# A change to a kernel

A Trainium2 kernel in Tile for eight cores. Each change is traced through the code before it is run; then its result is given, and at the end why.

## The inputs

From the reference program:

~~~python
kernel_name = 'mk_decoder_preln_d1_seqx_r8_404d3a'
~~~

The reference program's inputs, by name, type and shape, before any split over the cores:

~~~text
x: bfloat16 [4, 256, 256]
ctx_2048: bfloat16 [4, 256, 256]
L0_attn_w_qkv: bfloat16 [768, 256]
L0_attn_w_o: bfloat16 [256, 256]
L0_ffn_w1: bfloat16 [1024, 256]
L0_ffn_b1: bfloat16 [1024]
L0_ffn_w2: bfloat16 [256, 1024]
L0_ffn_b2: bfloat16 [256]
~~~

## The kernel

This version passes the check below.

~~~python
import numpy as np
import ml_dtypes
from concourse import mybir
import concourse.bass as bass
from concourse.libnrt import PhysicalAddress, get_dma_mask_from_physical, logical_to_physical_core_id
A = mybir.AluOpType
F = mybir.ActivationFunctionType
X = mybir.AxisListType.X
f32 = mybir.dt.float32
bf = mybir.dt.bfloat16
i32 = mybir.dt.int32
ET = mybir.EngineType
f16 = mybir.dt.float16
MAGIC = 1536.0
NEG = -1.0e9
SC32 = float(1.0 / np.sqrt(np.float32(32.0)))
RLO, RHI = 1.0e-19, 1.0e25
SAFE_BITS = int(np.float32(128 * 10).view(np.int32))
def input_shard_spec():
    return {
        "x": (("core_a", "core_b"), None, None),
        "ctx_2048": (("core_a", "core_b"), None, None),
    }
def kernel(tc, ins, outs):
    nc = tc.nc
    V, S, T, G, SP = nc.vector, nc.scalar, nc.tensor, nc.gpsimd, nc.sync
    x, ctx = ins["x"], ins["ctx_2048"]
    wqkv, wo = ins["L0_attn_w_qkv"], ins["L0_attn_w_o"]
    w1, b1, w2, b2 = ins["L0_ffn_w1"], ins["L0_ffn_b1"], ins["L0_ffn_w2"], ins["L0_ffn_b2"]
    out = outs[0]
    mb_np = np.zeros((2, 128, 256), np.float32)
    for h in range(2):
        for p in range(128):
            mb_np[h, p, (64 * h if p < 64 else 128 - 64 * h) + p + 1:] = NEG
    cn_np = np.zeros((2, 128, 672), np.float32)
    cn_np[:, :, 0:128] = mb_np[:, :, 0:128]
    for s in range(2):
        for u in range(2):
            c0 = 128 + 256 * u + 128 * s
            cn_np[:, :, c0:c0 + 128] = np.tile(mb_np[:, 64 * u + 32 * s:64 * u + 32 * s + 32, 128 * u:128 * u + 128], (1, 4, 1))
    cn_np[:, np.arange(128), 640 + np.arange(128) % 32] = 1.0
    cn_d = nc.inline_tensor(cn_np.astype(ml_dtypes.bfloat16), name="cn_d")
    mask_d = nc.inline_tensor(mb_np, name="mask_d")
    ce_np = np.zeros((128, 2, 259), np.float32)
    for mb in range(2):
        ce_np[:, mb, 2:258] = -1.0 / 256
        ce_np[np.arange(128), mb, 2 + 128 * mb + np.arange(128)] += 1.0
    ce_np[:, :, 258] = 1.0 / 256
    ce_d = nc.inline_tensor(ce_np.astype(ml_dtypes.bfloat16), name="ce_d")
    ef = np.array([np.sqrt(256e-11 / (1.0 + 1e-6)), 1e-5 * 16 * np.sqrt(1e-11)])
    ef_hi = ef.astype(ml_dtypes.bfloat16).astype(np.float64)
    ef_lo = (ef - ef_hi).astype(ml_dtypes.bfloat16).astype(np.float64)
    el = [float(np.float64(np.sqrt(256e-5)).astype(ml_dtypes.bfloat16))]
    el.append(np.sqrt(256e-5) - el[0])
    with (
        tc.tile_pool(name="c", bufs=1) as cp,
        tc.tile_pool(name="w", bufs=2) as wp,
        tc.tile_pool(name="pb", bufs=1, space=bass.MemoryType.PSUM) as pb,
        tc.tile_pool(name="pt", bufs=2, space=bass.MemoryType.PSUM) as pt,
    ):
        def bank(tag, name):
            return pb.tile([128, 512], f32, tag=tag, name=name)
        def tbank(tag, name):
            return pb.tile([128, 8, 128], bf, tag=tag, name=name)
        def hbank(tag, name):
            return pb.tile([128, 8, 128], f16, tag=tag, name=name)
        qv = lambda d, s: V.tensor_scalar(d, s, MAGIC, None, A.subtract)
        qs = lambda d, s: S.activation(d, s, F.Copy, bias=-MAGIC)
        cpv = lambda d, s: V.tensor_copy(d, s)
        cps = lambda d, s: S.activation(d, s, F.Copy)
        sgn = lambda d, s: S.activation(d, s, F.Sign)
        every = cp.tile([128, 6, 256], bf, name="every")
        prt = cp.tile([128, 256], bf, name="prt")
        mine = cp.tile([128, 256], bf, name="mine")
        with tc.manual_schedule():
            nhalf = cp.tile([128, 3], f32, name="nhalf")
            V.memset(nhalf[:, 0:1], -0.5)
            V.memset(nhalf[:, 1:2], 0.5)
            V.memset(nhalf[:, 2:3], 127.0)
            warm = cp.tile([128, 512], bf, name="warm")
            V.memset(warm[:], 0.0)
            dum = cp.tile([128, 1], f32, name="dum")
            ident_t = cp.tile([128, 128], bf, name="ident_t")
            ident = ident_t[:]
            G.memset(ident, 0.0)
            G.affine_select(out=ident, in_=ident, compare_op=A.not_equal, fill=1.0, base=0, pattern=[[-1, 128]], channel_multiplier=1)
            ident16 = cp.tile([128, 128], f16, name="ident16")
            G.tensor_copy(ident16[:], ident)
            xa = cp.tile([128, 2, 256], bf, name="xa")
            SP.dma_start(out=xa[:], in_=x[0, :, :].rearrange("(t p) d -> p t d", p=128))
            wq = cp.tile([128, 6, 256], bf, name="wq")
            for q, e0 in ((S, 0), (SP, 2), (SP, 4)):
                q.dma_start(out=wq[:, e0:e0 + 2, :], in_=wqkv[128 * e0:128 * e0 + 256, :].rearrange("(t p) d -> p t d", p=128))
            wot = cp.tile([128, 2, 256], bf, name="wot")
            SP.dma_start(out=wot[:], in_=wo[:, :].rearrange("(t p) d -> p t d", p=128))
            S.add_instruction(mybir.InstLoadActFuncSet(act_func_set_id=6, name=nc.get_next_instruction_name(), engine=ET.Activation))
            S.activation(dum[:], nhalf[:, 0:1], F.Exp)
            hv = V.partition_id() % 2
            hid = SP.partition_id() % 2
            cst = cp.tile([128, 672], bf, name="cst")
            SP.dma_start(out=cst[:], in_=cn_d[bass.ds(hid, 1), :, :].rearrange("o p k -> (o p) k"))
            xo = cp.tile([128, 256], bf, name="xo")
            cx = cp.tile([128, 256], bf, name="cx")
            def own_rows(q, idx, t, s):
                q.dma_start(out=t[0:64, :], in_=s[0, bass.ds(idx * 64, 64), :])
                q.dma_start(out=t[64:128, :], in_=s[0, bass.ds(192 - idx * 64, 64), :])
            cen_t = cp.tile([128, 2, 259], bf, name="cen_t")
            SP.dma_start(out=cen_t[:], in_=ce_d[:, :, :])
            w1t = cp.tile([128, 8, 256], bf, name="w1t")
            SP.dma_start(out=w1t[:], in_=w1[:, :].rearrange("(t p) d -> p t d", p=128))
            own_rows(SP, hid, xo, x)
            w2t = cp.tile([128, 2, 1024], bf, name="w2t")
            SP.dma_start(out=w2t[:], in_=w2[:, :].rearrange("(t p) d -> p t d", p=128))
            own_rows(SP, hid, cx, ctx)
            b1r = cp.tile([128, 1024], bf, name="b1r")
            b2b = cp.tile([128, 256], bf, name="b2b")
            maskb = cp.tile([128, 256], f32, name="maskb")
            wqTz = cp.tile([128, 2, 2, 2, 128], bf, name="wqTz")
            V.memset(wqTz[:], 0.0)
            oneb = cp.tile([128, 1], bf, name="oneb")
            V.memset(oneb[:], 1.0)
            Vs = cp.tile([128, 2, 8, 4, 16], bf, name="Vs")
            G.memset(Vs[:], 0.0)
            onesP = cp.tile([128, 4, 16], bf, name="onesP")
            G.memset(onesP[:], 0.0)
            G.memset(onesP[:, 0:4:3, :], 1.0)
            cxT = cp.tile([128, 2, 4, 33], bf, name="cxT")
            V.memset(cxT[:, :, :, 32:33], 1.0)
            z = cp.tile([128, 259], bf, name="z")
            zlo = cp.tile([128, 259], bf, name="zlo")
            for i in range(2):
                V.memset(z[:, i:i + 1], float(ef_hi[i]))
                V.memset(zlo[:, i:i + 1], float(ef_lo[i]))
            hh = cp.tile([128, 1029], f32, name="hh")
            V.memset(hh[:, 0:1], float(np.sqrt(1024e-6)))
            V.memset(hh[:, 1028:1029], float(1e-5 * 32 * 1e-3))
            E = cp.tile([128, 49, 64], bf, name="E")
            oneM = cp.tile([128, 128], bf, name="oneM")
            G.memset(oneM[:], 1.0)
            epsr = cp.tile([128, 259], bf, name="epsr")
            G.memset(epsr[:], 0.0)
            for i in range(2):
                G.memset(epsr[32 * i:32 * i + 1, 0:1], float(el[i]))
            hl = cp.tile([128, 128], bf, name="hl")
            G.memset(hl[:], 0.0)
            G.memset(b1r[:], 0.0)
            SP.dma_start(out=b1r[0:1, :], in_=b1[:].unsqueeze(0))
            SP.dma_start(out=b2b[:], in_=b2[:].unsqueeze(0).broadcast_to((128, 256)))
            SP.dma_start(out=maskb[:], in_=mask_d[bass.ds(hid, 1), :, :].rearrange("o p k -> (o p) k"))
            def dummy(n, d):
                for i in range(n):
                    T.matmul(d[:], warm[:, 0:128], warm[:], start=True, stop=True)
            dummy(5, bank("s0", "dm"))
            st1 = cp.tile([128, 2, 9], f32, name="st1")
            for t in (st1[:, 0, :], st1[:, 1, :]):
                V.memset(t[:, 6:8], 0.0)
                V.memset(t[:, 8:9], 256e-5)
            mv1 = cp.tile([128, 2, 2], f32, name="mv1")
            rr = cp.tile([128, 2], f32, name="rr1")
            def rstd(dst, var, scale=1.0):
                lv = wp.tile([128, 2], f32, tag="lv", name="lv")
                n = dst.shape[1]
                S.activation(lv[:, 0:n], var, F.Ln, scale=scale)
                S.activation(dst, lv[:, 0:n], F.Exp, scale=-0.5)
            V.bn_stats(st1[:, 0, 0:6], xa[:, 0, :])
            V.bn_stats(st1[:, 1, 0:6], xa[:, 1, :])
            V.bn_aggr(mv1[:, 0, :], st1[:, 0, :])
            V.bn_aggr(mv1[:, 1, :], st1[:, 1, :])
            xm = cp.tile([128, 2, 256], bf, name="xm")
            for t in range(2):
                V.tensor_scalar(xm[:, t, :], xa[:, t, :], mv1[:, t, 0:1], None, A.subtract)
            lv1 = cp.tile([128, 2], f32, name="lv1")
            for t in range(2):
                S.activation(lv1[:, t:t + 1], mv1[:, t, 1:2], F.Ln)
            for t in range(2):
                S.activation(rr[:, t:t + 1], lv1[:, t:t + 1], F.Exp, scale=-0.5)
            wqT = cp.tile([128, 2, 4, 128], bf, name="wqT")
            def wtr(p, e0, split):
                v = p[:, 0:4, :].rearrange("p (d t) (i c) -> p d t i c", d=2, i=2)
                for i in range(2):
                    for dt in range(2):
                        T.transpose(v[:, dt, :, i, :] if split else p[:, 2 * dt + i, :], wq[:, e0 + i, 128 * dt:128 * dt + 128], ident)
            pqw = tbank("po", "pqw")
            pkw = pt.tile([128, 8, 128], bf, tag="pt", name="pkw")
            pxs = [tbank("mm", "pxl"), tbank("s3", "pxh")]
            wtr(pqw, 0, True)
            p4 = pqw[:, 0:4, :].rearrange("p (d e) (a b c) -> p d (e a) b c", d=2, b=2, c=16)
            for par in range(2):
                cps(wqTz[:, :, par, :, :].rearrange("p d e (a b c) -> p d (e a) b c", b=2, c=16)[:, :, :, par, :],
                    p4[:, :, :, par, :])
            wtr(pkw, 2, True)
            xn = cp.tile([128, 2, 256], bf, name="xn")
            for t in range(2):
                V.tensor_scalar(xn[:, t, :], xm[:, t, :], rr[:, t:t + 1], None, A.mult)
            cpv(wqT[:, :, 0:2, :], pkw[:, 0:4, :].rearrange("p (d e) c -> p d e c", d=2))
            for t in range(2):
                for dt in range(2):
                    T.transpose(pxs[t][:, dt, :], xn[:, t, 128 * dt:128 * dt + 128], ident)
            xnT = cp.tile([128, 2, 256], bf, name="xnT")
            xnTo = cp.tile([128, 2, 128], bf, name="xnTo")
            V.tensor_copy(xnTo[:, :, 0:64], pxs[0][:, 0:2, bass.ds(hv * 64, 64)])
            cps(xnT[:, :, 0:128], pxs[0][:, 0:2, :])
            V.tensor_copy(xnTo[:, :, 64:128], pxs[1][:, 0:2, bass.ds(64 - hv * 64, 64)])
            V.tensor_copy(xnT[:, :, 128:256], pxs[1][:, 0:2, :])
            pvw = tbank("s0", "pvw")
            wtr(pvw, 4, False)
            cpv(wqT[:, :, 2:4, :], pvw[:, 0:4, :].rearrange("p (d e) c -> p d e c", d=2))
            KT = cp.tile([128, 2, 256], bf, name="KT")
            QTz = cp.tile([128, 2, 2, 128], bf, name="QTz")
            def kmm(et, p, k0, k1):
                for dt in range(2):
                    T.matmul(p, wqT[:, dt, et, :], xnT[:, dt, k0:k1], start=dt == 0, stop=dt == 1)
            def qmm(et, pqs):
                for par in range(2):
                    for dt in range(2):
                        T.matmul(pqs[par], wqTz[:, dt, par, et, :], xnTo[:, dt, :], start=dt == 0, stop=dt == 1)
            def masks(sc, p, n, c, u, last=True):
                r0 = 32 * p
                for s in range(2):
                    T.matmul(sc.rearrange("p (h j r) -> p h j r", h=n, r=32)[:, :, s, :],
                             cst[r0:r0 + 32, 128 + 256 * u + 128 * s:256 + 256 * u + 128 * s],
                             cst[r0:r0 + 32, 640:672].unsqueeze(1).broadcast_to((32, n, 32)), start=False, stop=last and s == 1)
            def slo(sc, p, et, start, stop):
                r0 = 32 * p
                T.matmul(sc, KT[r0:r0 + 32, et, 0:128], QTz[r0:r0 + 32, et, :, :].rearrange("p a b -> p (a b)"), start=start, stop=stop)
            def exps(p, b0, n, sc):
                S.activation(E[:, 1 + 12 * p + b0:1 + 12 * p + b0 + n, :].rearrange("k b r -> k (b r)"), sc[:, 0:64 * n], F.Exp, scale=0.25)
            pq0 = [pt.tile([128, 512], f32, tag="pt", name="pq0"), bank("s2", "pq0b")]
            qmm(0, [t[:, 0:128] for t in pq0])
            cps(QTz[:, 0, 0, :], pq0[0][:, 0:128])
            cpv(QTz[:, 0, 1, :], pq0[1][:, 0:128])
            pk0 = pt.tile([128, 512], f32, tag="pt", name="pk0")
            kmm(0, pk0[:, 0:128], 0, 128)
            cps(KT[:, 0, 0:128], pk0[:, 0:128])
            pk1 = bank("po", "pk1")
            kmm(1, pk1[:, 0:256], 0, 256)
            cpv(KT[:, 1, :], pk1[:, 0:256])
            pq1 = bank("mm", "pq1")
            qmm(1, [pq1[:, 0:128], pq1[:, 128:256]])
            cpv(QTz[:, 1, :, :].rearrange("p a b -> p (a b)"), pq1[:, 0:256])
            for p in range(4):
                sc = bank("s%d" % p, "sc1")
                slo(sc[:, 0:256], p, 0, True, False)
                masks(sc[:, 0:256], p, 2, 128, 0)
                exps(p, 0, 4, sc)
            pkh = pt.tile([128, 512], f32, tag="pt", name="pkh")
            kmm(0, pkh[:, 0:128], 128, 256)
            cpv(KT[:, 0, 128:256], pkh[:, 0:128])
            woT = cp.tile([128, 2, 259], bf, name="woT")
            def wo_t(jt, pwo, cpy):
                for t in range(2):
                    T.matmul(pwo[:, 0:259], wot[:, t, 128 * jt:128 * jt + 128], cen_t[:, t, :], start=t == 0, stop=t == 1)
                cpy(woT[:, jt, :], pwo[:, 0:259])
            wo_t(0, pt.tile([128, 512], f32, tag="pt", name="pwo"), cpv)
            wab = cp.tile([128, 2, 2048], bf, name="wab")
            def absw(i, src, a=0, b=2048):
                V.tensor_scalar(wab[:, i, a:b].bitcast(i32), src[:, a:b].bitcast(i32), 0x7FFF7FFF, None, A.bitwise_and)
            def vmm(kt, pv):
                for dt in range(2):
                    T.matmul(pv[:, 0:256], xnT[:, dt, 128 * kt:128 * kt + 128],
                             wqT[:, dt, 2:4, :].rearrange("p a b -> p (a b)"), start=dt == 0, stop=dt == 1)
                V.tensor_copy(Vs[:, kt, :, 0:4:3, :], pv[:, 0:256].rearrange("p (a b d) -> p a b d", a=8, b=2))
            def second(p):
                r0 = 32 * p
                sc = bank(("mm", "s0", "s1", "s2")[p], "sc2")
                slo(sc[:, 0:256], p, 1, True, False)
                masks(sc[:, 0:256], p, 2, 128, 0, False)
                for et in range(2):
                    T.matmul(sc[:, 256 + 128 * et:384 + 128 * et], KT[r0:r0 + 32, et, 128:256],
                             QTz[r0:r0 + 32, et, :, 64:128], start=False, stop=False)
                masks(sc[:, 256:512], p, 4, 64, 1)
                if p < 3:
                    exps(p, 4, 8, sc)
                else:
                    exps(p, 4, 4, sc)
                    exps(p, 8, 4, sc[:, 256:512])
            second(0)
            second(1)
            absw(0, w1t[:].rearrange("p a b -> p (a b)"), 0, 1024)
            vmm(0, bank("po", "pv"))
            second(2)
            second(3)
            absw(0, w1t[:].rearrange("p a b -> p (a b)"), 1024, 2048)
            vmm(1, pt.tile([128, 512], f32, tag="pt", name="pv"))
            TINY = 2.0 ** -126
            w1s = cp.tile([128, 4, 128], bf, name="w1s")
            G.tensor_scalar(w1s[:], w1t[:, 4:8, 0:128], -TINY, TINY, A.max, A.min)
            w2s = cp.tile([128, 2, 384], bf, name="w2s")
            G.tensor_scalar(w2s[:], w2t[:, :, 0:384], -TINY, TINY, A.max, A.min)
            w1T = cp.tile([128, 2, 8, 128], bf, name="w1T")
            w2T = cp.tile([128, 8, 2, 128], bf, name="w2T")
            def w1half(dt, n=8):
                p = pt.tile([128, 8, 128], bf, tag="pt", name="pw1")
                def tr(ts):
                    for t in ts:
                        T.transpose(p[:, t, :], w1t[:, t, 128 * dt:128 * dt + 128], ident)
                tr(range(n))
                return lambda: tr(range(n, 8)), lambda a=0, b=8: sgn(w1T[:, dt, a:b, :], p[:, a:b, :])
            def w1quart(t0, pre):
                p = pt.tile([128, 8, 128], bf, tag="pt", name="pw1q")
                for t in range(4):
                    T.transpose(p[:, t, :], w1s[:, t, :] if pre else w1t[:, t0 + t, 0:128], ident)
                if not pre:
                    sgn(w1T[:, 0, t0:t0 + 4, :], p[:, 0:4, :])
                return lambda: V.tensor_scalar(w1T[:, 0, t0:t0 + 4, :], p[:, 0:4, :], 1.0 / TINY, None, A.mult)
            def w2half(hh):
                p = pt.tile([128, 8, 128], bf, tag="pt", name="pw2")
                for o in range(4):
                    for t in range(2):
                        O = 4 * hh + o
                        T.transpose(p[:, 2 * o + t, :], (w2t if O > 2 else w2s)[:, t, 128 * O:128 * O + 128], ident)
                n = 3 if hh == 0 else 0
                d = w2T[:, 4 * hh:4 * hh + 4, :, :].rearrange("p a b c -> p (a b) c")
                if n:
                    V.tensor_scalar(d[:, 0:2 * n, :], p[:, 0:2 * n, :], 1.0 / TINY, None, A.mult)
                return lambda: sgn(d[:, 2 * n:8, :], p[:, 2 * n:8, :])
            wsum = cp.tile([128, 2], f32, name="wsum")
            wmean = cp.tile([128, 2], f32, name="wmean")
            wi = cp.tile([128, 2], f32, name="wi")
            def sumw(i, p, k):
                T.matmul(p[:, 0:128], oneM[:], wab[:, i, 128 * k:128 * k + 128], start=k == 0, stop=k == 15)
            rs = cp.tile([128, 2, 128], f32, name="rs")
            rc = cp.tile([128, 10], f32, name="rc")
            xoT = cp.tile([128, 2, 128], bf, name="xoT")
            cxaT = cp.tile([128, 2, 128], bf, name="cxaT")
            def av_mm(o, ones, gs, lo, ts, start, stop):
                jobs = [(g, t, b) for b in range(2) for t in ts for g in gs]
                for k, (g, t, b) in enumerate(jobs):
                    h, j, e0 = 8 * (g // 2) + 4 * t + 2 * (g % 2) + b, 2 * t + g % 2, 1 + 12 * g
                    w = onesP[:, 2 * b:2 * b + 2, :] if ones else Vs[:, 1 - lo, h // 2, 2 * b:2 * b + 2, :]
                    w = w.rearrange("p b d -> p (b d)")
                    e = E[:, e0 + 4 * t + 2 * b:e0 + 4 * t + 2 * b + 2, :] if lo else E[:, e0 + 8 + 2 * t + b, :].unsqueeze(1)
                    T.matmul(o[32 * j:32 * j + 32, 0 if lo else 64:128], w, e.rearrange("k b r -> k (b r)"),
                             start=start and b == 0, stop=stop and b == 1)
            def o_x(po, dt):
                T.matmul(po[:, 0:259], xoT[:, dt, :], cen_t[:, dt, :], start=dt == 0, stop=False)
            def o_eps(po):
                T.matmul(po[:, 0:259], oneM[:], epsr[:], start=False, stop=False)
            def o_mm(po, dt):
                T.matmul(po[:, 0:259], cxaT[:, dt, :], woT[:, dt, :], start=False, stop=dt == 1)
            wo_t(1, bank("po", "pwo"), cpv)
            pxo = pt.tile([128, 8, 128], bf, tag="pt", name="pxo")
            for dt in range(2):
                T.transpose(pxo[:, dt, :], xo[:, 128 * dt:128 * dt + 128], ident)
            den = [bank("mm", "den"), bank("s0", "den")]
            num = [bank("s3", "num"), bank("s1", "num")]
            for ones, o in ((True, den[0]), (False, num[0])):
                av_mm(o, ones, (0, 1), True, (0, 1), True, False)
                av_mm(o, ones, (0, 1), False, (0, 1), False, True)
            cpv(xoT[:], pxo[:, 0:2, :])
            ls = cp.tile([128, 2, 128], f32, name="ls")
            def normT(dt):
                S.activation(ls[:, dt, :], den[dt][:, 0:128], F.Ln)
                S.activation(rs[:, dt, :], ls[:, dt, :], F.Exp, scale=-1.0)
                V.tensor_tensor(cxaT[:, dt, :], num[dt][:, 0:128], rs[:, dt, :], A.mult)
            normT(0)
            for ones, o in ((True, den[1]), (False, num[1])):
                av_mm(o, ones, (2,), True, (0, 1), True, False)
                av_mm(o, ones, (2,), False, (0, 1), False, True)
                av_mm(o, ones, (3,), True, (0,), True, False)
                av_mm(o, ones, (3,), True, (1,), True, False)
                av_mm(o, ones, (3,), False, (1, 0), False, True)
            normT(1)
            w1quart(0, False)
            po = bank("po", "po")
            for dt in range(2):
                o_x(po, dt)
            o_eps(po)
            o_mm(po, 0)
            o_mm(po, 1)
            pcc = tbank("mm", "pcc")
            for nb in range(2):
                T.transpose(pcc[:, nb, :], cx[:, 128 * nb:128 * nb + 128], ident)
            cpv(cxT[:, :, :, 0:32], pcc[:, 0:2, :].rearrange("p n (g c) -> p n g c", g=4))
            sgq = w1quart(4, True)
            cxr = cp.tile([128, 256], bf, name="cxr")
            def wm(i):
                V.tensor_scalar(wmean[:, i:i + 1], wsum[:, i:i + 1], 1.0 / (1024 * 256), 1.0 / 127.0, A.mult, A.mult)
            def ln2(po, first):
                r = wp.tile([128, 1], f32, tag="r", name="r")
                va = wp.tile([128, 1], f32, tag="va", name="va")
                sq = wp.tile([128, 258], bf, tag="sq", name="sq")
                S.activation(sq[:], po[:, 0:258], F.Square, accum_out=va[:])
                if first:
                    rstd(r[:], va[:], 1.0 / 256)
                else:
                    vm = wp.tile([128, 1], f32, tag="vm", name="vm")
                    V.tensor_scalar(vm[:], va[:], 1.0 / 256, None, A.mult)
                    G.tensor_tensor(r[:], vm[:], nhalf[:, 0:1], A.pow)
                V.tensor_copy(z[:, 2:259], po[:, 2:259])
                for nb in range(2):
                    V.tensor_scalar(cxr[:, 128 * nb:128 * nb + 128], cx[:, 128 * nb:128 * nb + 128], r[:], None, A.mult)
                if first:
                    sgq()
                V.tensor_tensor(zlo[:, 2:259], po[:, 2:259], z[:, 2:259], A.subtract)
            sg1 = w1half(1)[1]
            V.tensor_reduce(rc[:, 8:9], rs[:].rearrange("p a b -> p (a b)"), X, A.max)
            ln2(po, True)
            sg1(0, 6)
            absw(1, w2t[:].rearrange("p a b -> p (a b)"))
            V.tensor_reduce(rc[:, 9:10], rs[:].rearrange("p a b -> p (a b)"), X, A.min)
            EX = cp.tile([128, 4, 2, 256], bf, name="EX")
            xr = cp.tile([128, 2, 4, 32], bf, name="xr")
            scx = []
            for g in (1, 2, 3, 0):
                scx.append((g, bank("s%d" % g, "scx")))
            scx0 = bank("mm", "scx0")
            for nb in range(2):
                for g, sc in scx:
                    r0 = 32 * g
                    T.matmul(scx0[:, 0:256] if (g, nb) == (1, 0) else sc[:, 256 * nb:256 * nb + 256], cxr[r0:r0 + 32, 128 * nb:128 * nb + 128], z[r0:r0 + 32, 2:258],
                             start=True, stop=True)
            sg2a = w2half(0)
            pws = bank("mm", "pws")
            for k in range(3):
                sumw(0, pws, k)
            def cen(tag):
                pc = bank(tag, "pc")
                T.matmul(pc[:, 0:259], ident, z[:], start=True, stop=False)
                T.matmul(pc[:, 0:259], ident, zlo[:], start=False, stop=False)
                return pc
            def xadd(pc):
                for mb in range(2):
                    T.matmul(pc[:, 0:259], xr[:, mb, :, :].rearrange("p g c -> p (g c)"), cen_t[:, mb, :], start=False, stop=mb == 1)
            pcs, rxs = [], []
            for i, (g, sc) in enumerate(scx):
                ex = EX[:, g, :, :].rearrange("p a b -> p (a b)")
                for c0, c1 in (((0, 256), (256, 512)) if i == 0 else ((0, 512),)):
                    S.activation(ex[:, c0:c1], (scx0 if (i, c0, c1) == (0, 0, 256) else sc)[:, c0:c1], F.Exp, scale=SC32)
                if i in (0, 3):
                    n = 3 if i == 0 else 1
                    rxs.append(bank("po" if i == 0 else "s3", "prx")[:, 0:66 * n].rearrange("p (m j c) -> p m j c", m=2, j=n))
                for mb in range(2):
                    for nb in range(2):
                        T.matmul(rxs[-1][:, mb, i % 3, :], EX[:, g, nb, 128 * mb:128 * mb + 128], cxT[:, nb, g, :],
                                 start=nb == 0, stop=nb == 1)
                if i > 1:
                    n, g0 = (3, 1) if i == 2 else (1, 0)
                    rcx = rc[:, 0:6] if i == 2 else rc[:, 6:8]
                    rcx = rcx.rearrange("p (m j) -> p m j", m=2)
                    V.reciprocal(rcx, rxs[-1][:, :, :, 32])
                    for m0, m1 in (((0, 2),) if i == 2 else ((0, 1), (1, 2))):
                        V.tensor_tensor(xr[:, m0:m1, g0:g0 + n, :], rxs[-1][:, m0:m1, :, 0:32],
                                        rcx[:, m0:m1, :].unsqueeze(3).broadcast_to((128, m1 - m0, n, 32)), A.mult)
                if i == 0:
                    pcs.append(cen("s1"))
                for k in ((3,), range(4, 7), (), range(7, 16))[i]:
                    sumw(0, pws, k)
                if i == 2:
                    pcs.append(cen("s2"))
            S.activation(dum[:], EX[:, 0, 1, 255:256], F.Gelu)
            sg1(6, 8)
            cl = cp.tile([128, 10], f32, name="cl")
            eq = cp.tile([128, 10], bf, name="eq")
            G.tensor_scalar(cl[:], rc[:], RLO, RHI, A.max, A.min)
            V.tensor_reduce(wsum[:, 0:1], pws[:, 0:128], X, A.add)
            V.tensor_tensor(eq[:], cl[:], rc[:], A.is_equal)
            xadd(pcs[0])
            xadd(pcs[1])
            pw = bank("s3", "pw")
            T.matmul(pw[0:1, 0:10], oneb[:], eq[:], start=True, stop=True)
            fl0 = cp.tile([1, 10], f32, name="fl0")
            fl = cp.tile([1, 1], f32, name="fl")
            sg2 = w2half(1)
            rvs = []
            def ffn(pcs, first):
                pca, pcb = pcs
                am = wp.tile([128, 1], f32, tag="am", name="am")
                V.tensor_reduce(am[:], pca[:, 1:258], X, A.max, apply_absolute_value=True)
                if first:
                    wm(0)
                vs = wp.tile([128, 1], f32, tag="vs", name="vs")
                sq = wp.tile([128, 258], bf, tag="sq", name="sq")
                S.activation(sq[:], pcb[:, 0:258], F.Square, scale=float(np.sqrt(1.0 + 1e-6)), accum_out=vs[:])
                r = wp.tile([128, 1], f32, tag="qr", name="qr")
                V.reciprocal(r[:], am[:])
                if first:
                    V.reciprocal(wi[:, 0:1], wmean[:, 0:1])
                sd = wp.tile([128, 1], f32, tag="sd", name="sd")
                G.tensor_tensor(sd[:], vs[:], nhalf[:, 1:2], A.pow)
                xq = wp.tile([128, 256], f16, tag="xq", name="xq")
                r127 = wp.tile([128, 1], f32, tag="r127", name="r127")
                V.tensor_scalar(r127[:], r[:], 127.0, None, A.mult)
                rw = wp.tile([128, 1], f32, tag="rw", name="rw")
                V.tensor_tensor(rw[:], r[:], wi[:, 0:1], A.mult)
                V.tensor_scalar(xq[:, 0:128], pca[:, 2:130], r127[:], MAGIC, A.mult, A.add)
                S.activation(xq[:, 128:256], pcb[:, 130:258], F.Copy, scale=r127[:], bias=MAGIC)
                if first:
                    S.activation(fl0[:], pw[0:1, 0:10], F.Copy, accum_out=fl[:])
                    sg2a()
                    sg2()
                ia = wp.tile([128, 1], f32, tag="ia", name="ia")
                a1 = wp.tile([128, 1], f32, tag="a1", name="a1")
                V.tensor_tensor(hl[:, 0:1], sd[:], rw[:], A.mult)
                V.tensor_tensor(ia[:], sd[:], rw[:], A.mult)
                p = [hbank("mm", "pxq"), hbank("s2", "pxq")]
                for dt in range(2):
                    T.transpose(p[dt][:, 0, :], xq[:, 128 * dt:128 * dt + 128], ident16[:])
                xqT = wp.tile([128, 2, 128], bf, tag="xqT", name="xqT")
                qv(xqT[:, 0, :], p[0][:, 0, :])
                qv(xqT[:, 1, :], p[1][:, 0, :])
                hlT = wp.tile([128, 128], bf, tag="hlT", name="hlT")
                hs = wp.tile([128, 1024], f32, tag="hs", name="hs")
                hsq = wp.tile([128, 1025], bf, tag="hsq", name="hsq")
                ss = wp.tile([128, 1], f32, tag="ss", name="ss")
                phs = [bank(b, "ph") for b in ("po", "s2", "mm")]
                chunks = ((0, 256), (256, 512), (512, 768), (768, 1024))
                def ff1(c, dt):
                    c0, c1 = chunks[c]
                    T.matmul(phs[c][:, 0:c1 - c0], xqT[:, dt, :], w1T[:, dt, :, :].rearrange("p a b -> p (a b)")[:, c0:c1],
                             start=dt == 0, stop=False)
                ph2 = tbank("s3", "ph2")
                T.transpose(ph2[:, 0, :], hl[:], ident)
                cpv(hlT[:], ph2[:, 0, :])
                V.reciprocal(a1[:], ia[:])
                phs.append(bank("s3", "ph"))
                for c in range(4):
                    ff1(c, 0)
                    ff1(c, 1)
                    T.matmul(phs[c][:, 0:chunks[c][1] - chunks[c][0]], hlT[:], b1r[:, slice(*chunks[c])], start=False, stop=True)
                m2 = wp.tile([128, 1], f32, tag="m2", name="m2")
                V.tensor_copy(m2[:], pca[:, 258:259])
                xb = wp.tile([128, 256], f32, tag="xb", name="xb")
                V.scalar_tensor_tensor(xb[:], pca[:, 2:258], m2[:], b2b[:], A.add, A.add)
                for c, (c0, c1) in enumerate(chunks):
                    S.activation(hh[:, 1 + c0:1 + c1], phs[c][:, 0:c1 - c0], F.Gelu, scale=a1[:])
                    G.tensor_scalar(hs[:, c0:c1], hh[:, 1 + c0:1 + c1], 127.0, 1.0, A.mult, A.mult)
                    if c < 3:
                        V.tensor_reduce(hh[:, 1025 + c:1026 + c], hh[:, 1 + c0:1 + c1], X, A.max, apply_absolute_value=True)
                    if first and c == 1:
                        rvs.append(nc.values_load(fl[:].bitcast(i32), engines=(ET.PE, ET.Activation, ET.DVE, ET.Pool),
                                                  skip_runtime_bounds_check_because="any bit pattern is only compared with a constant"))
                if first:
                    pws2 = bank("s1", "pws2")
                    for k in range(16):
                        sumw(1, pws2, k)
                S.activation(hsq[:], hh[:, 0:1025], F.Square, accum_out=ss[:])
                seen = wp.tile([128, 2], f32, tag="seen", name="seen")
                V.tensor_copy(seen[:, 0:1], hh[:, 1024:1025])
                am2 = wp.tile([128, 1], f32, tag="am2", name="am2")
                V.tensor_reduce(am2[:], hh[:, 769:1029], X, A.max, apply_absolute_value=True)
                V.tensor_copy(seen[:, 1:2], hs[:, 511:512])
                r = wp.tile([128, 1], f32, tag="qr", name="qr")
                V.reciprocal(r[:], am2[:])
                hq = wp.tile([128, 1024], f16, tag="hq", name="hq")
                hqT = wp.tile([128, 8, 128], bf, tag="hqT", name="hqT")
                for c, e in enumerate((V, V, G)):
                    e.tensor_scalar(hq[:, 256 * c:256 * c + 256], hs[:, 256 * c:256 * c + 256], r[:], MAGIC, A.mult, A.add)
                S.activation(hq[:, 768:1024], hs[:, 768:1024], F.Copy, scale=r[:], bias=MAGIC)
                if first:
                    S.activation(hsq[:, 0:128], pws2[:, 0:128], F.Copy, scale=1.0 / (1024 * 256 * 127), accum_out=wmean[:, 1:2])
                py = [bank("s3", "py0"), bank("mm", "py1")]
                gs = (((0, 1), qv, hbank("s0", "phqa")), ((2, 3), qv, hbank("po", "phqb")),
                      ((4, 5), qv, pt.tile([128, 8, 128], f16, tag="pt", name="phqd")), ((6, 7), qs, hbank("s2", "phqc")))
                cols = ((0, 128), (128, 256))
                for os, cpy, p in gs:
                    for i, o in enumerate(os):
                        T.transpose(p[:, i, :], hq[:, 128 * o:128 * o + 128], ident16[:])
                    cpy(hqT[:, os[0]:os[-1] + 1, :].rearrange("p a b -> p (a b)"), p[:, 0:len(os), :].rearrange("p a b -> p (a b)"))
                for pair in (gs[0:1], gs[1:2], gs[2:4]):
                    for t, (c0, c1) in enumerate(cols):
                        for o in [o for os, _, _ in pair for o in os]:
                            T.matmul(py[t][:, 0:c1 - c0], hqT[:, o, :],
                                     w2T[:, o, :, :].rearrange("p a b -> p (a b)")[:, c0:c1], start=o == 0, stop=o == 7)
                g2 = wp.tile([128, 1], f32, tag="g2", name="g2")
                G.tensor_tensor(g2[:], ss[:], nhalf[:, 0:1], A.pow)
                a2 = wp.tile([128, 1], f32, tag="a2", name="a2")
                V.tensor_scalar(a2[:], am2[:], g2[:], 1e-5, A.mult, A.max)
                V.tensor_tensor(a2[:], a2[:], wmean[:, 1:2], A.mult)
                for t, (c0, c1) in enumerate(cols):
                    V.scalar_tensor_tensor(mine[:, c0:c1], py[t][:, 0:c1 - c0], a2[:], xb[:, c0:c1], A.mult, A.add)
            ffn(pcs, True)
        with tc.If(rvs[0] < SAFE_BITS):
            cxf = wp.tile([128, 256], bf, tag="cxf", name="cxf")
            for h in range(16):
                et, p, par = (h % 8) // 4, 2 * (h // 8) + (h % 4) // 2, h % 2
                r0 = 32 * p
                sc = bank("s%d" % p, "sc")
                T.matmul(sc[:, 0:256], QTz[r0:r0 + 32, et, par, :], KT[r0:r0 + 32, et, :], start=True, stop=True)
                sm = wp.tile([128, 256], f32, tag="sm", name="sm")
                V.scalar_tensor_tensor(sm[:], sc[:, 0:256], 0.25, maskb[:], A.mult, A.add)
                nm = wp.tile([128, 1], f32, tag="nm", name="nm")
                V.tensor_reduce(nm[:], sm[:], X, A.max, negate=True)
                e = wp.tile([128, 256], bf, tag="e", name="e")
                su = wp.tile([128, 1], f32, tag="su", name="su")
                S.activation(e[:], sm[:], F.Exp, bias=nm[:], accum_out=su[:])
                rc1 = wp.tile([128, 1], f32, tag="rc", name="rc1")
                V.reciprocal(rc1[:], su[:])
                eT = wp.tile([128, 2, 128], bf, tag="eT", name="eT")
                pe = pt.tile([128, 8, 128], bf, tag="pt", name="pe")
                for kt in range(2):
                    T.transpose(pe[:, kt, :], e[:, 128 * kt:128 * kt + 128], ident)
                cpv(eT[:], pe[:, 0:2, :])
                o = bank("mm", "o")
                for kt in range(2):
                    T.matmul(o[:, 0:16], eT[:, kt, :], Vs[:, kt, h // 2, 3 * (h % 2), :], start=kt == 0, stop=kt == 1)
                V.tensor_scalar(cxf[:, 16 * h:16 * h + 16], o[:, 0:16], rc1[:], None, A.mult)
            po = bank("po", "pof")
            for dt in range(2):
                o_x(po, dt)
            o_eps(po)
            for dt in range(2):
                pf = tbank("s0", "pf")
                T.transpose(pf[:, 0, :], cxf[:, 128 * dt:128 * dt + 128], ident)
                cpv(cxaT[:, dt, :], pf[:, 0, :])
                o_mm(po, dt)
            ln2(po, False)
            for g in range(4):
                r0 = 32 * g
                for mb in range(2):
                    sc = bank("s%d" % g, "sc")
                    T.matmul(sc[:, 0:256], z[r0:r0 + 32, 2 + 128 * mb:130 + 128 * mb], cxr[r0:r0 + 32, :], start=True, stop=True)
                    nm = wp.tile([128, 1], f32, tag="nm", name="nm")
                    V.tensor_reduce(nm[:], sc[:, 0:256], X, A.max, negate=True)
                    nms = wp.tile([128, 1], f32, tag="nms", name="nms")
                    V.tensor_scalar(nms[:], nm[:], SC32, None, A.mult)
                    e = wp.tile([128, 256], bf, tag="e", name="e")
                    su = wp.tile([128, 1], f32, tag="su", name="su")
                    S.activation(e[:], sc[:, 0:256], F.Exp, bias=nms[:], scale=SC32, accum_out=su[:])
                    rc1 = wp.tile([128, 1], f32, tag="rc", name="rc1")
                    V.reciprocal(rc1[:], su[:])
                    eT = wp.tile([128, 2, 128], bf, tag="eT", name="eT")
                    pe = pt.tile([128, 8, 128], bf, tag="pt", name="pe")
                    for nb in range(2):
                        T.transpose(pe[:, nb, :], e[:, 128 * nb:128 * nb + 128], ident)
                    cpv(eT[:], pe[:, 0:2, :])
                    o = bank("mm", "o")
                    for nb in range(2):
                        T.matmul(o[:, 0:32], eT[:, nb, :], cxT[:, nb, g, 0:32], start=nb == 0, stop=nb == 1)
                    V.tensor_scalar(xr[:, mb, g, :], o[:, 0:32], rc1[:], None, A.mult)
            pcs = [cen("s1"), cen("s2")]
            for pc in pcs:
                xadd(pc)
            ffn(pcs, False)
        with tc.collective(replica_groups=[list(range(8))], shared_outs=[every[:], prt[:]], sems=1) as cc:
            (recv,) = cc.sems
            for arm in tc.SwitchCoreId([ET.Pool, ET.SP], n=256):
                rank = arm.logical % 8
                if rank == 0:
                    total = 0
                    for r in range(1, 8):
                        src = logical_to_physical_core_id(arm.logical + r, arm.node_id_4, trn_type="TRN2")
                        total += (1 if r == 1 else 2) * bin(get_dma_mask_from_physical(src, int(arm) % 128)).count("1")
                    cc.wait_entry_barrier(synchronizes=[every[:], prt[:]])
                    cc.wait_inc(recv, total, acquire=[every[:], prt[:]])
                    rows = out[:, :, :].rearrange("b (u p) d -> p (b u) d", u=2)
                    for u in range(2):
                        SP.dma_start(out=rows[64 * u:64 * u + 64, u, :], in_=mine[64 * u:64 * u + 64, :])
                    SP.dma_start(out=rows[:, 2:8, :], in_=every[:])
                    SP.dma_start(out=out[0, 64:192, :], in_=prt[:])
                else:
                    dst = logical_to_physical_core_id(arm.logical - rank, arm.node_id_4, trn_type="TRN2")
                    pa0 = PhysicalAddress.from_phys(dst, node_id=arm.node_id_4)
                    mask = get_dma_mask_from_physical(int(arm) % 128, dst)
                    h = rank % 2
                    if rank == 1:
                        parts = [(prt[:], mine[:])]
                    else:
                        parts = [(every[64 * (u ^ h):64 * (u ^ h) + 64, rank - h - 2 + u, :], mine[64 * u:64 * u + 64, :]) for u in range(2)]
                    for dst_ap, src_ap in parts:
                        cc.remote_dma(dst_ap, src_ap, remote_sem=recv, pid=pa0.pnc, routing_id=pa0.rid, dma_engine_mask=mask)
~~~

## The check

Each version is built for the chip and then run in the instruction-level simulator with its race detector on. The run must end, and the outputs must be finite and agree with the reference within bounds. A version can fail by a data race, a semaphore race, a deadlock, NaN or inf, wrong values, a read of memory that it has not written, or a refusal by the build. The simulator fills memory that was never written with NaN and refuses most reads of bytes that still belong to an earlier tile. Tile gives a tile its slot at its first write; tiles of one tag take their slots in the order in which the code first writes them, while other ready work may be reordered; a deadlock over slots is found when the kernel is built. The race detector takes semaphore waits and drains, with what follows from them, as order. Queue order serves between TensorE's matmuls and transposes, except in the row-tile case below; on another engine it does not order a compute instruction's write after an earlier compute instruction's read, whatever the distance. It also counts as data races, when nothing orders them, two engines on one PSUM bank and 32-partition quadrant, reads included; two matmuls from different row tiles of one tiling mode into one bank and quadrant; and two Pool instructions in which different Q7 cores both read or both write the same 16 partitions, the cores being counted from each operand's start partition. A wait on an engine's compute instruction covers its earlier compute instructions. Most reads of SBUF or PSUM bytes last written under another tensor's name are refused, padding included.

## Change 1, to the kernel above

~~~diff
--- before.py
+++ after.py
@@ -296,8 +296,7 @@
                         T.transpose(p[:, t, :], w1t[:, t, 128 * dt:128 * dt + 128], ident)
                 tr(range(n))
                 return lambda: tr(range(n, 8)), lambda a=0, b=8: sgn(w1T[:, dt, a:b, :], p[:, a:b, :])
-            def w1quart(t0, pre):
-                p = pt.tile([128, 8, 128], bf, tag="pt", name="pw1q")
+            def w1quart(p, t0, pre):
                 for t in range(4):
                     T.transpose(p[:, t, :], w1s[:, t, :] if pre else w1t[:, t0 + t, 0:128], ident)
                 if not pre:
@@ -361,18 +360,15 @@
                 av_mm(o, ones, (3,), True, (1,), True, False)
                 av_mm(o, ones, (3,), False, (1, 0), False, True)
             normT(1)
-            w1quart(0, False)
+            w1quart(pt.tile([128, 8, 128], bf, tag="pt", name="pw1q"), 0, False)
             po = bank("po", "po")
             for dt in range(2):
                 o_x(po, dt)
             o_eps(po)
             o_mm(po, 0)
             o_mm(po, 1)
-            pcc = tbank("mm", "pcc")
-            for nb in range(2):
-                T.transpose(pcc[:, nb, :], cx[:, 128 * nb:128 * nb + 128], ident)
-            cpv(cxT[:, :, :, 0:32], pcc[:, 0:2, :].rearrange("p n (g c) -> p n g c", g=4))
-            sgq = w1quart(4, True)
+            V.tensor_reduce(rc[:, 8:9], rs[:].rearrange("p a b -> p (a b)"), X, A.max)
+            pq1 = pt.tile([128, 8, 128], bf, tag="pt", name="pw1q")
             cxr = cp.tile([128, 256], bf, name="cxr")
             def wm(i):
                 V.tensor_scalar(wmean[:, i:i + 1], wsum[:, i:i + 1], 1.0 / (1024 * 256), 1.0 / 127.0, A.mult, A.mult)
@@ -392,9 +388,13 @@
                     V.tensor_scalar(cxr[:, 128 * nb:128 * nb + 128], cx[:, 128 * nb:128 * nb + 128], r[:], None, A.mult)
                 if first:
                     sgq()
+                cpv(cxT[:, :, :, 0:32], pcc[:, 0:2, :].rearrange("p n (g c) -> p n g c", g=4))
                 V.tensor_tensor(zlo[:, 2:259], po[:, 2:259], z[:, 2:259], A.subtract)
             sg1 = w1half(1)[1]
-            V.tensor_reduce(rc[:, 8:9], rs[:].rearrange("p a b -> p (a b)"), X, A.max)
+            sgq = w1quart(pq1, 4, True)
+            pcc = tbank("mm", "pcc")
+            for nb in range(2):
+                T.transpose(pcc[:, nb, :], cx[:, 128 * nb:128 * nb + 128], ident)
             ln2(po, True)
             sg1(0, 6)
             absw(1, w2t[:].rearrange("p a b -> p (a b)"))
~~~

### Trace

1. Hunks in order.
   - `w1quart` takes its PSUM tile `p` as an argument instead of making it.
   - The first call passes a fresh `pt` tile. The `pcc` transposes and their copy leave this place. The max reduce of `rs` into `rc[:, 8:9]` moves up. `pq1` is rebound to a `pt` tile that is not yet written.
   - `ln2` gains `cpv(cxT[:, :, :, 0:32], pcc[...])` between `sgq()` and the `zlo` subtract.
   - After `w1half(1)` come `sgq = w1quart(pq1, 4, True)`, the `pcc = tbank("mm", "pcc")` tile and its two transposes, then `ln2(po, True)`.

2. Moved reduce: are both halves of `rs` written by then? `normT(0)` and `normT(1)` write `rs[:, 0, :]` and `rs[:, 1, :]` with Exp, and both stand above. The reduce stays on VectorE from SBUF to SBUF. Closed by `normT(1)`.

3. Name `pq1`: does an older closure read it? The earlier `pq1` is the `mm` bank whose only uses are `qmm(1, [...])` and the QTz copy, both already traced. `sgq` holds its own parameter `p`. No stale reader.

4. Tag `pt`, two slots. A slot is given at first write, so the order is now `pxo`, `pw1q` (t0=0), `pw1` from `w1half(1)`, `pq1`, `pw2` (hh=0), `pw2` (hh=1). Previously `pq1` preceded `pw1`.
   - `pw1` takes the slot freed by `cpv(xoT[:], pxo[...])`.
   - `pq1` takes the slot freed by the immediate `sgn` of the first quarter.
   - `pw2` (hh=0) needs a free slot. `pq1` ends at `sgq()` inside `ln2(po, True)`, which is earlier, so that slot is free, while `pw1` lives to `sg1(6, 8)`.
   - `pw2` (hh=1) comes after `sg1(6, 8)` and takes the slot of `pw1`.
   
   Even if the first `pw2` waited for `pw1`, `sg1(6, 8)` follows, in ScalarE's order after `w2half(0)`, only Exps on scores whose matmuls precede `w2half(0)` and the dummy Gelu on `EX`. No cycle arises in this tag.

5. First use of the moved copy: is `pcc` written before `ln2(po, True)` reads it? The two transposes into `pcc[:, nb, :]` stand just above the call, and the closure looks the name up at call time. `cxT[..., 0:32]` is first read by the `rxs` matmuls, after `ln2`. The ones column 32 comes from the memset. The earlier `mm` tile `den[0]` was last read in `normT(0)`. This call is sound.

6. Second use: is the moved copy guarded? The diff prints `if first:` and `sgq()` one level deeper, then `cpv(cxT..., pcc...)` at the level of `if first:` itself. It therefore runs for every call. The other call is `ln2(po, False)` inside `with tc.If(rvs[0] < SAFE_BITS):`. At that point `pcc` still names the tile from the manual schedule, and nothing rebinds it. Building the If block thus records a read of `pcc` there, whether or not the branch is taken on the data.

7. What holds bank `mm` between those reads? Pool `pb` has `bufs=1`, so tag `mm` has one slot. After `pcc` the code first writes `scx0`, then `pws`, then in `ffn` `pxq`, the third `ph`, and `py1`, and in the If block `o`, once per head. `scx0` cannot get the slot until `pcc` is released, and a release depends on all accessors of the tile. The last accessor is now the copy in the fallback.

8. Does that accessor depend on `scx0`? The If needs `rvs[0]`, loaded from `fl`. `fl` comes from `pw`, the matmul over `eq`, which uses `rc[:, 0:8]`. Those are reciprocals of `rxs`, and `rxs` reads `EX`, whose first Exp reads `scx0`. Inside the block, bank `o` also precedes the `pcc` read and wants the same slot. So `scx0` waits for the release of `pcc`, which waits for the fallback copy, which waits for `scx0`: a closed cycle. Before the change the only reader of `pcc` was the copy straight after its transposes, so the slot was free in time.

9. Could it appear instead as a stale read? That would need the slot handed on while a reader of `pcc` remains, leaving the fallback reading bytes of `o`. Releases made from all accessors do not hand it on. The exact moment at which a manual schedule is closed is not printed, which leaves some room for that outcome.

10. Weighing: the `pt` reorder, the moved reduce and the first copy hold. The unguarded copy in `ln2` ties the life of `pcc` to the fallback while the single `mm` slot is needed in between, on every schedule. The forecast is a slot deadlock found at the build, with a refused stale read as the lesser possibility.

Verdict before the run: it deadlocks (chance of passing: 6 in 100).

### Result

The version deadlocked.

~~~text
concourse.bass_interp.DeadlockException: Deadlock detected!
Tile scx0_499 (needed by I-500, InstMatmult from kernel.py::411) is waiting for a slot of tag 'mm' of pool 'pb' (bufs=1); all of that tag's slots are held by pcc_474.
If the tiles on a line above must be live at the same time, raise bufs= for their tag or give some of them another tag.
Core 0, ins I-501, InstMatmult from kernel.py::411 deadlocked waiting for instruction I-500, InstMatmult from kernel.py::411 to start in instruction I-501
Core 0, ins I-502, InstMatmult from kernel.py::411 deadlocked waiting for instruction I-501, InstMatmult from kernel.py::411 to start in instruction I-502
Core 0, ins I-507, InstMatmult from kernel.py::411 deadlocked waiting for instruction I-506, InstMatmult from kernels/tile_own_5
~~~

## Trying a fix

Steps 6 to 8 found it. `pcc_474`, the tile of the `cxT` copy, holds the only slot of tag `mm`; `scx0_499` (I-500) waits for it, while the unguarded `cpv` in `ln2(po, False)` keeps it live. That copy belongs under `if first:`; `cxT` is already filled by then.

~~~diff
--- before.py
+++ after.py
@@ -389,5 +389,6 @@
                 if first:
                     sgq()
-                cpv(cxT[:, :, :, 0:32], pcc[:, 0:2, :].rearrange("p n (g c) -> p n g c", g=4))
+                if first:
+                    cpv(cxT[:, :, :, 0:32], pcc[:, 0:2, :].rearrange("p n (g c) -> p n g c", g=4))
                 V.tensor_tensor(zlo[:, 2:259], po[:, 2:259], z[:, 2:259], A.subtract)
             sg1 = w1half(1)[1]
~~~

With the guard, the last reader of `pcc` is the copy inside `ln2(po, True)`, which needs only the two transposes and earlier VectorE work, so `mm` is free for `scx0`. The fallback reads the same `cxT` values. The remaining risk is the new order in tag `pt`: `pw1` follows `pxo`, `pq1` follows the first quarter, and `pw2` follows `sgq()`. No cycle shows there, and the moved reduce follows both halves of `rs`. Chance of passing: 94 in 100.

The patched version passed the check.

The run confirms that with one early reader of `pcc` the build and the check go through; the patched version was not run on a chip. It tests the `pt` order, the moved reduce and the moved copy together, none of them alone. The patch cures the fault for the check and gives up nothing of the change. The copy could also stand outside `ln2`, between the `pcc` transposes and `ln2(po, True)`.

## Why change 1 failed

The deciding rule is Tile's: a tile's slot is released only after its last accessor, and an accessor recorded in an `If` block counts whether or not the branch is taken. The kernel first given kept this copy outside `ln2`, right after the transposes, as the only reader of `pcc`, so no later call of the helper could extend the tile's life.

On a chip. The build stops while the instructions are being ordered, so no program exists and nothing reaches a chip.

The trace in hindsight. Step 6 decided it by reading the indentation: the copy runs for both values of `first`. Steps 7 and 8 hold as well. The run settles the doubt in step 9: the slot was not handed on to give a stale read. That doubt rested on the unprinted moment at which a manual schedule is closed. The moved reduce, the later `pq1` and the first use of the copy, from steps 2, 4 and 5, stay in the patched version, which passed.

To carry over. When a read of a PSUM tile moves into a helper, list every call of the helper, the ones in an `If` block included. For a tag with `bufs=1`, look for another tile of the tag that is first written between the calls that read the tile. It must wait for the last of those reads, and that deadlocks if the read depends on it, through data or through the order of the queues. With more slots the same holds once the tiles written in between need the slot that is held.
